# A change to a kernel

A Trainium2 kernel in Tile for eight cores. Each change is traced through the code before it is run; then its result is given, and at the end why.

## The kernel

This version passes the check below.

~~~python
import numpy as np
import ml_dtypes
import concourse.bass as bass
import concourse.tile as tile
from concourse import mybir
BF = mybir.dt.bfloat16
F32 = mybir.dt.float32
ALU = mybir.AluOpType
AF = mybir.ActivationFunctionType
AX = mybir.AxisListType
EPS_LN = 1e-5
def input_shard_spec():
    return {"L0_attn_hidden_states": (("core_a", "core_b", "hbm"), None, None)}
def _consts():
    p = np.arange(128)[:, None]
    f = np.arange(128)[None, :]
    same = (p // 32) == (f // 32)
    cols = {}
    parts = []
    off = 0
    def add(name, a):
        nonlocal off
        full = np.zeros((128, a.shape[1]), np.float32)
        full[: a.shape[0]] = a
        cols[name] = (off, a.shape[0], a.shape[1])
        parts.append(full)
        off += a.shape[1]
    hs = ((p // 32) == np.arange(4)[None, :]).astype(np.float32)
    i32 = np.arange(32)[None, :]
    add("ident", (p == f).astype(np.float32))
    add("hsel", hs)
    add("negL", -(i32 < (p % 32)).astype(np.float32))
    add("r32", (i32 == (p % 32)).astype(np.float32))
    add("bd", same.astype(np.float32))
    add("maskP", ((p % 32) <= i32).astype(np.float32))
    add("negI", -(p == f).astype(np.float32))
    add("cent", (p == f) - same / 32.0)
    add("hsel32", hs / 32.0)
    add("cen128", (p == f) - np.full((128, 128), 1 / 128.0))
    add("avg", np.full((128, 128), 1 / 128.0))
    for pi in (0, 1, 3):
        for s in range(2):
            m = np.zeros((128, 32), np.float32)
            for h in range(4):
                m[h * 32:(h + 1) * 32, 8 * pi + 2 * h + s] = 1 / 32.0
            add(f"sel{pi}{s}", m)
    add("rep32", (np.arange(32)[:, None] == (f % 32)).astype(np.float32))
    add("ones", np.ones((1, 128), np.float32))
    return np.concatenate(parts, 1), cols
WARM = 7
def kernel(tc, ins, outs):
    nc = tc.nc
    g = {k.replace("L0_attn_", "a_").replace("L0_ffn_", "f_"): v[tuple(slice(None) for _ in v.shape)] for k, v in ins.items()}
    carr, ccols = _consts()
    ctab = nc.inline_tensor(carr.astype(ml_dtypes.bfloat16), name="ctab")
    CW = carr.shape[1]
    CA = 196
    V, S, P, T = nc.vector, nc.scalar, nc.gpsimd, nc.tensor
    LNEXP = "natural_log_exp_and_others"
    with tc.sbuf_pool(name="sb", bufs=1) as sb:
        ob = sb.tile([128, 2, 128], BF, name="ob")
        every = sb.tile([128, 8, 256], BF, name="every")
        with tc.manual_schedule():
            _body(tc, nc, g, ctab, ccols, CW, CA, V, S, P, T, LNEXP, sb, ob)
        with tc.collective(replica_groups=[list(range(8))], shared_outs=[every[:]], sems=1) as cc:
            (recv,) = cc.sems
            inc = cc.remote_dma_broadcast_einops(every[:], ob[:].rearrange("p t d -> p (t d)"), remote_sem=recv, repeat="R p f -> S p R f")
            cc.wait_inc(recv, inc, acquire=[every[:]])
        nc.sync.dma_start(out=outs[0].rearrange("r (p t) d -> p r (t d)", t=2), in_=every[:])
def _body(tc, nc, g, ctab, ccols, CW, CA, V, S, P, T, LNEXP, sb, ob):
    with tc.psum_pool(name="ps", bufs=1) as pp:
        def ps(shape, dt=F32):
            return pp.tile(shape, dt, name="ps", tag="ps", bufs=8)
        late = _attn(tc, nc, g, ctab, ccols, CW, CA, V, S, P, T, LNEXP, sb, ps)
        _tail(tc, nc, g, ctab, ccols, CW, CA, V, S, P, T, LNEXP, sb, ps, ob, late)
def _attn(tc, nc, g, ctab, ccols, CW, CA, V, S, P, T, LNEXP, sb, ps):
    def st(shape, dt, name, **k):
        return sb.tile(shape, dt, name=name, **k)
    def mm(out, lhsT, rhs, start=True, stop=True):
        T.matmul(out, lhsT, rhs, start=start, stop=stop, skip_group_check=True)
    xt = st([128, 2, 128], BF, "xt")
    ct = st([128, CW], BF, "ct")
    W3 = st([128, 3, 128], BF, "W3")
    cw = st([128, 3, 4], BF, "cw")
    wb = st([4, 128], BF, "wb")
    fw = st([128, 68], BF, "fw")
    P.memset(fw[:, 0:65:64], 0.0)
    gw1 = st([128, 2, 160], BF, "gw1")
    gw2 = st([16, 256], BF, "gw2")
    b1b = st([128, 2], BF, "b1b")
    row = st([1, 36], BF, "row")
    onw = st([32, 1], BF, "onw")
    wo = st([128, 128], BF, "wo")
    xp = st([128, 2, 128], BF, "xp")
    wg = st([128, 8], BF, "wg")
    w11 = st([128, 8, 256], BF, "w11")
    w12 = st([128, 8, 256], BF, "w12")
    w2 = st([128, 8, 2, 128], BF, "w2")
    S.dma_start(cw[:, 0, :], g["a_kconv_w"][:, :])
    S.dma_start(W3[:, 0, :], g["a_Wk"][:, :])
    D = nc.sync.dma_start
    D(xt[:], g["a_hidden_states"][0].rearrange("(t p) d -> p t d", p=128))
    D(ct[:, 0:CA], ctab[:, 0:CA])
    D(wb[:], g["a_Wb"][:, :])
    D(cw[:, 1, :], g["a_vconv_w"][:, :])
    D(W3[:, 1, :], g["a_Wv"][:, :])
    D(fw[:, 1:64], g["a_fir_long_w"].rearrange("h d k -> (h d) k"))
    D(fw[:, 65:68], g["a_fir_short_w"].rearrange("h d k -> (h d) k"))
    D(cw[:, 2, :], g["a_qconv_w"][:, :])
    D(W3[:, 2, :], g["a_Wq"][:, :])
    D(ct[:, CA:CW], ctab[:, CA:CW])
    D(row[:, 0:4], g["a_log_temp"].unsqueeze(0))
    D(row[:, 4:20], g["a_floor_raw"].rearrange("h p -> (h p)").unsqueeze(0))
    D(row[:, 20:36], g["a_base_bias"].rearrange("h p -> (h p)").unsqueeze(0))
    D(gw1[:], g["a_gate_w1"].rearrange("(a p) c -> p a c", p=128))
    D(gw2[:], g["a_gate_w2"][:, :])
    D(b1b[:], g["a_gate_b1"].rearrange("(a p) -> p a", p=128))
    D(onw[:], g["a_onorm_w"].unsqueeze(1))
    D(wo[:], g["a_Wo"][:, :])
    D(xp[:], g["a_hidden_states"][0].rearrange("(p t) d -> p t d", t=2))
    D(wg[:], g["f_Wg"][:, :])
    D(w11[:], g["f_W11"].rearrange("e h i -> h e i"))
    D(w12[:], g["f_W12"].rearrange("e h i -> h e i"))
    D(w2[:], g["f_W2"].rearrange("e (a p) h -> p e a h", p=128))
    def C(name):
        o, rows, w = ccols[name]
        return ct[0:rows, o:o + w]
    ident = C("ident")
    warm = st([128, 512], BF, "warm")
    V.memset(warm[:], 0.0)
    epsc = st([128, 2], F32, "epsc")
    P.memset(epsc[:, 0:1], EPS_LN)
    P.memset(epsc[:, 1:2], 1e-6)
    xnT = st([128, 3 + 256], BF, "xnT")
    PB = st([128, 4, 318], BF, "PB")
    vpad = PB[:, 3, :]
    vT = PB[:, 3, 62:318]
    P.memset(xnT[:, 0:3], 0.0)
    P.memset(PB[:, 3, 0:62], 0.0)
    km = st([128, 8, 128], BF, "km")
    PTx = st([128, 4, 2, 128], BF, "PTx")
    V.memset(km[:], 0.0)
    V.memset(PTx[:], 0.0)
    S.preload_act_table_set(LNEXP)
    wps = ps([128, 512])
    for i in range(WARM):
        mm(wps[:], warm[:, 0:128], warm[:])
    bs = st([128, 2, 6], F32, "bs")
    mv = st([128, 2, 2], F32, "mv")
    rs = st([128, 2], F32, "rs")
    for t in range(2):
        V.bn_stats(bs[:, t, :], xt[:, t, :])
    for t in range(2):
        V.bn_aggr(mv[:, t, :], bs[:, t, :])
    S.activation(rs[:], mv[:, :, 1], AF.Ln, bias=epsc[:, 0:1])
    S.activation(rs[:], rs[:], AF.Exp, scale=-0.5)
    xn = st([128, 2, 128], BF, "xn")
    for t in range(2):
        V.tensor_scalar(xn[:, t, :], xt[:, t, :], mv[:, t, 0:1], rs[:, t:t + 1], ALU.subtract, ALU.mult)
    dgs, wps3 = [], []
    def wtap_mm(j):
        wp = ps([128, 4, 128])
        mm(wp[:], W3[:, j, :], dgs[j][:])
        wps3.append(wp)
    def diag(j):
        dg = st([128, 4, 128], BF, f"dg{j}")
        P.affine_select(dg[:], cw[:, j, :].unsqueeze(2).to_broadcast([128, 4, 128]),
                        [[0, 4], [1, 128]], ALU.is_equal, 0.0, base=0, channel_multiplier=-1)
        dgs.append(dg)
    for j in range(3):
        diag(j)
    nh = st([128, 8], F32, "nh")
    P.memset(nh[:], -0.5)
    Vs = st([128, 4, 316], BF, "Vs")
    P.memset(Vs[:, :, 0:60], 0.0)
    M17 = st([128, 32, 17], BF, "M17")
    P.tensor_copy(M17[:], C("r32").unsqueeze(2).to_broadcast([128, 32, 17]))
    FW = st([128, 4, 17], BF, "FW")
    Wd = st([128, 4, 32, 17], BF, "Wd")
    wt = [st([128, 4, 128], BF, f"wt{j}") for j in range(3)]
    wtap_mm(0)
    S.copy(wt[0][:], wps3[0][:])
    S.preload_act_table_set("silu_and_others")
    tp = ps([128, 2, 128], BF)
    for t in range(2):
        T.transpose(tp[:, t, :], xn[:, t, :], ident)
    V.tensor_copy(xnT[:, 3:259], tp[:].rearrange("p t d -> p (t d)"))
    wtap_mm(1)
    V.tensor_copy(wt[1][:], wps3[1][:])
    flp = []
    def fwt():
        FWp = ps([128, 4, 17])
        for s in range(4):
            for h in range(4):
                mm(FWp[32 * s:32 * s + 32, h, :], ident[:, 32 * h:32 * h + 32], fw[:, s:s + 65:4], start=(h == 0))
        S.copy(FW[:], FWp[:])
    def fwd():
        for h in range(4):
            P.tensor_tensor(Wd[:, h], FW[:, h, :].unsqueeze(1).to_broadcast([128, 32, 17]), M17[:], ALU.mult)
    def vsh(x):
        vp = ps([128, 2, 256])
        for hh in range(2):
            h = 2 * x + hh
            for s in range(4):
                mm(vp[32 * s:32 * s + 32, hh, :], ident[:, 32 * h:32 * h + 32], vpad[:, 59 + s:315 + s], start=(hh == 0))
        S.copy(Vs[:, 2 * x:2 * x + 2, 60:316], vp[:])
    firq = list(range(17))
    def fill(n):
        if not flp:
            flp.append(ps([128, 2, 256]))
        fl = flp[0]
        for _ in range(n):
            if not firq:
                return
            m = firq.pop(0)
            for h in range(4):
                hs = slice(32 * h, 32 * h + 32)
                if m < 16:
                    mm(fl[hs, 1, :], Wd[:, h, :, m], Vs[:, h, 4 * m:4 * m + 256], start=(m == 0))
                else:
                    mm(fl[hs, 0, :], Wd[:, h, :, m], Vs[:, h, 60:316], start=False)
    def warmers(n):
        wps = ps([128, 512])
        for _ in range(n):
            mm(wps[:], warm[:, 0:128], warm[:])
    kT = st([128, 256], BF, "kT")
    qT = st([128, 256], BF, "qT")
    cps = []
    def conv(j):
        cp = ps([128, 256])
        for t in range(4):
            mm(cp[:], wt[j][:, t, :], xnT[:, t:t + 256], start=(t == 0), stop=(t == 3))
        cps.append(cp)
    conv(0)
    S.activation(kT[:], cps[0][:], AF.Silu)
    wbp = ps([128, 4], BF)
    wbT = st([128, 4], BF, "wbT")
    T.transpose(wbp[:], wb[:], ident[0:4, 0:4])
    V.tensor_copy(wbT[:], wbp[:])
    small = ps([128, 2, 2, 4])
    wtap_mm(2)
    for t in range(2):
        mm(small[:, 0, t, :], xnT[:, 3 + 128 * t:131 + 128 * t], wbT[:])
    conv(1)
    beta = st([128, 8], F32, "beta")
    S.activation(beta[:], small[:, 0].rearrange("p a b -> p (a b)"), AF.Tanh, scale=0.5)
    S.copy(wt[2][:], wps3[2][:])
    S.activation(vT, cps[1][:], AF.Silu)
    k2 = st([128, 256], BF, "k2")
    V.tensor_mul(k2[:], kT[:], kT[:])
    def gram(rhs):
        G = [ps([128, 2, 32]) for _ in range(4)]
        for t in range(2):
            for c in range(4):
                for h in range(4):
                    hs, cs = slice(32 * h, 32 * h + 32), slice(128 * t + 32 * c, 128 * t + 32 * c + 32)
                    mm(G[h][32 * c:32 * c + 32, t, :], kT[hs, cs], rhs[hs, cs])
        return G
    GQ = gram(kT)
    for t in range(2):
        mm(small[:, 1, t, :], k2[:, 128 * t:128 * t + 128], C("hsel"))
    ktp = ps([128, 2, 128], BF)
    for t in range(2):
        T.transpose(ktp[:, t, :], kT[:, 128 * t:128 * t + 128], ident)
    fwt()
    conv(2)
    S.activation(qT[:], cps[2][:], AF.Silu)
    S.preload_act_table_set(LNEXP)
    vtp = ps([128, 2, 128], BF)
    for t in range(2):
        T.transpose(vtp[:, t, :], vT[:, 128 * t:128 * t + 128], ident)
    V.tensor_scalar(beta[:], beta[:], 1.0, 0.5, ALU.add, ALU.mult)
    ske = st([128, 8], F32, "ske")
    V.tensor_scalar(ske[:], small[:, 1].rearrange("p a b -> p (a b)"), 1e-6, None, ALU.add)
    rk = st([128, 8], F32, "rk")
    P.tensor_tensor(rk[:], ske[:], nh[:], ALU.pow)
    fwd()
    dd = st([128, 8], F32, "dd")
    A1 = st([128, 4, 2, 32], F32, "A1")
    nL = C("negL").unsqueeze(1).to_broadcast([128, 2, 32])
    V.tensor_tensor(A1[:, 0], GQ[0][:], nL, ALU.mult)
    V.reciprocal(dd[:], ske[:])
    V.tensor_tensor(A1[:, 1], GQ[1][:], nL, ALU.mult)
    V.tensor_mul(dd[:], dd[:], beta[:])
    V.tensor_tensor(A1[:, 2], GQ[2][:], nL, ALU.mult)
    V.tensor_tensor(A1[:, 3], GQ[3][:], nL, ALU.mult)
    X = st([128, 4, 2, 96], BF, "X", tag="X", bufs=2)
    AT = st([128, 4, 2, 32], BF, "AT", tag="AT", bufs=2)
    ddb = dd[:].rearrange("p (t h) -> p h t", t=2).unsqueeze(3).to_broadcast([128, 4, 2, 32])
    rkb = rk[:].rearrange("p (t h) -> p h t", t=2).unsqueeze(3).to_broadcast([128, 4, 2, 32])
    V.tensor_tensor(X[:, :, :, 0:32], A1[:], ddb, ALU.mult)
    V.transpose(AT[:], X[:, :, :, 0:32])
    V.tensor_tensor(X[:, :, :, 64:96], ktp[:].rearrange("p t (h d) -> p h t d", h=4), ddb, ALU.mult)
    V.tensor_mul(rk[:], rk[:], beta[:])
    V.tensor_tensor(X[:, :, :, 32:64], vtp[:].rearrange("p t (h d) -> p h t d", h=4), rkb, ALU.mult)
    kt = st([128, 2, 128], BF, "kt")
    V.tensor_copy(kt[:], ktp[:])
    q2 = st([128, 256], BF, "q2")
    V.tensor_mul(q2[:], qT[:], qT[:])
    PQ = gram(qT)
    PT = st([128, 4, 2, 32], BF, "PT")
    for h in range(4):
        S.copy(PT[:, h], PQ[h][:])
    P.tensor_tensor(PT[:].rearrange("p h t d -> p (h t) d"), PT[:].rearrange("p h t d -> p (h t) d"),
                    C("maskP").unsqueeze(1).to_broadcast([128, 8, 32]), ALU.mult)
    for c in range(4):
        q = slice(32 * c, 32 * c + 32)
        P.tensor_copy(PTx[q, :, :, q], PT[q])
    rq = st([128, 256], F32, "rq")
    P4 = st([128, 2, 128, 4], BF, "P4")
    W = _gate_weights(tc, C, S, V, P, T, mm, ps, st, ident, gw1, gw2, b1b, row, onw, wo, xt, LNEXP)
    prods = st([128, 4, 4, 256], BF, "prods")
    paths = [PB[:, i, 62:318] for i in range(4)]
    P.tensor_mul(prods[:, 3, 3, :], paths[3], paths[3])
    for it in range(5):
        lo = 0 if it < 4 else 32
        SQ = []
        for x in range(2):
            sqt = ps([128, 2, 2, 96])
            hs = slice(2 * x, 2 * x + 2)
            for c in range(4):
                q = slice(32 * c, 32 * c + 32)
                mm(sqt[q, :, :, 32:96], ident[q, q], X[q, hs, :, 32:96], start=True, stop=False)
            for hh in range(2):
                for t in range(2):
                    for c in range(4):
                        q = slice(32 * c, 32 * c + 32)
                        mm(sqt[q, hh, t, lo:96], AT[q, 2 * x + hh, t, :], X[q, 2 * x + hh, t, lo:96], start=False)
            SQ.append(sqt)
        Xn = st([128, 4, 2, 96], BF, "X", tag="X", bufs=2)
        if it < 4:
            ATn = st([128, 4, 2, 32], BF, "AT", tag="AT", bufs=2)
            V.tensor_copy(Xn[:, 0:2, :, 0:32], SQ[0][:, :, :, 0:32])
            S.copy(Xn[:, 0:2, :, 32:96], SQ[0][:, :, :, 32:96])
            V.transpose(ATn[:, 0:2], Xn[:, 0:2, :, 0:32])
            S.copy(Xn[:, 2:4, :, 0:32], SQ[1][:, :, :, 0:32])
            q = slice(32 * it, 32 * it + 32)
            V.tensor_copy(km[q, it:8:4, :], kt[q, :, :])
            S.copy(Xn[:, 2:4, :, 32:96], SQ[1][:, :, :, 32:96])
            V.transpose(ATn[:, 2:4], Xn[:, 2:4, :, 0:32])
            AT = ATn
        else:
            V.tensor_copy(Xn[:, 0:2, :, 32:96], SQ[0][:, :, :, 32:96])
            S.copy(Xn[:, 2:4, :, 32:96], SQ[1][:, :, :, 32:96])
            fill(4)
        X = Xn
        if it == 0:
            sq = ps([128, 256])
            mm(sq[:], C("bd"), q2[:])
            vsh(0)
        elif it == 1:
            W["norms"](0)
            vsh(1)
        elif it == 2:
            S.activation(rq[:], sq[:], AF.Ln, bias=epsc[:, 1:2])
            S.activation(rq[:], rq[:], AF.Exp, scale=-0.5)
            W["norms"](1)
        elif it == 3:
            W["norms"](2)
            mps = [ps([128, 4, 128]) for _ in range(2)]
            for i in range(2):
                mm(mps[i][:], ident, C("negI").unsqueeze(1).to_broadcast([128, 4, 128]), start=True, stop=False)
            W["norms"](3)
            W["part"](2)
        if it == 4:
            W["part"](3)
        if it < 2:
            warmers(1)
        else:
            fill(2)
    MT = st([128, 8, 128], BF, "MT")
    Bp = ps([128, 8, 32])
    def U(h, t):
        return X[:, h, t, 32:64]
    def Wk(h, t):
        return X[:, h, t, 64:96]
    def bmm(c):
        for h in range(4):
            mm(Bp[32 * h:32 * h + 32, c, :], km[:, c, 32 * h:32 * h + 32], U(h, c // 4), start=(c == 0), stop=False)
    bmm(0)
    for t in range(2):
        for h in range(4):
            mm(mps[t][32 * h:32 * h + 32, :, 32 * h:32 * h + 32], Wk(h, t), km[:, 4 * t:4 * t + 4, 32 * h:32 * h + 32], start=False, stop=True)
        for c in range(max(1, 4 * t), min(4 * t + 4, 7)):
            bmm(c)
    fill(3)
    Sc = st([128, 8, 32], BF, "Sc")
    V.tensor_copy(Sc[:, 1, :], Bp[:, 0, :])
    S.mul(MT[:, 1, :], mps[0][:, 1, :], -1.0)
    S.mul(MT[:, 2:4, :], mps[0][:, 2:4, :], -1.0)
    S.mul(MT[:, 4:7, :], mps[1][:, 0:3, :], -1.0)
    S.preload_act_table_set("gelu_and_others")
    SBD = st([128, 8, 128], BF, "SBD")
    Qn = st([128, 256], BF, "Qn")
    def sbd(c):
        V.tensor_tensor(SBD[:, c, :].rearrange("p (h d) -> p h d", h=4), Sc[:, c, :].unsqueeze(1).to_broadcast([128, 4, 32]),
                        C("bd").rearrange("p (h d) -> p h d", h=4), ALU.mult)
    def intra(O, part):
        for t in range(2):
            for h in range(4):
                mm(O[32 * h:32 * h + 32, 128 * t:128 * t + 128], (U, Wk)[part](h, t), PTx[:, h, t, :], start=(t == 0), stop=False)
    s2s = {}
    def squared(src):
        cpx = ps([128, 256])
        mm(cpx[:], C("cent"), src)
        s2 = st([128, 256], BF, "s2", tag="s2", bufs=4)
        S.activation(s2[:], cpx[:], AF.Square)
        return s2
    def p4(i):
        pt_ = ps([128, 2, 128], BF)
        for t in range(2):
            T.transpose(pt_[:, t, :], paths[i][:, 128 * t:128 * t + 128], ident)
        return pt_
    def step(c):
        mm(Bp[:, c, :], MT[:, c, :], Sc[:, c, :], start=False, stop=True)
    def evac(c):
        V.tensor_copy(Sc[:, c + 1, :], Bp[:, c, :])
        sbd(c)
    step(1)
    fill(2)
    evac(1)
    step(2)
    Qp = ps([128, 256])
    intra(Qp, 1)
    evac(2)
    step(3)
    op = ps([128, 256])
    intra(op, 0)
    evac(3)
    fill(17)
    S.copy(PB[:, 0:2, 62:318], flp[0][:])
    V.tensor_tensor(Qn[:], qT[:], Qp[:], ALU.subtract)
    step(4)
    W["part"](0)
    evac(4)
    step(5)
    s2s[3] = squared(paths[3])
    s2s[1] = squared(paths[1])
    evac(5)
    s2s[0] = squared(paths[0])
    step(6)
    W["part"](1)
    for c in range(1, 6):
        mm(op[:, 32 * c:32 * c + 32], SBD[:, c, :], Qn[:, 32 * c:32 * c + 32], start=False)
    stp = ps([32, 256])
    for n, pi in enumerate((3, 1, 0)):
        mm(stp[:], C(f"sel{pi}0"), paths[pi], start=(n == 0), stop=False)
        mm(stp[:], C(f"sel{pi}1"), s2s[pi][:], start=False, stop=(n == 2))
    stt = st([32, 256], BF, "stt")
    evac(6)
    sbd(7)
    S.copy(stt[:], stp[:])
    for c in range(6, 8):
        mm(op[:, 32 * c:32 * c + 32], SBD[:, c, :], Qn[:, 32 * c:32 * c + 32], start=False)
    dT = paths[2]
    V.tensor_tensor(dT[:, 0:192], op[:, 0:192], rq[:, 0:192], ALU.mult)
    V.tensor_tensor(dT[:, 192:256], op[:, 192:256], rq[:, 192:256], ALU.mult)
    hps = [ps([128, 256]) for _ in range(2)]
    for a in range(2):
        cs = slice(128 * a, 128 * a + 128)
        mm(hps[a][:], W["w1x"][:, cs], xnT[:, 3:259], start=True, stop=False)
        mm(hps[a][:], W["w1s"][:, cs], stt[:], start=False, stop=False)
    p40 = p4(0)
    p41 = p4(1)
    S.copy(P4[:, :, :, 0], p40[:])
    S.copy(P4[:, :, :, 1], p41[:])
    return dict(locals())
def _tail(tc, nc, g, ctab, ccols, CW, CA, V, S, P, T, LNEXP, sb, ps, ob, L):
    st, mm, C, ident, W, paths, PB, dT, squared, s2s, xnT, P4, xp, epsc, wg, w11, w12, w2, stt, p40, p41, p4, warm, prods, hps, vtp = (
        L[k] for k in "st mm C ident W paths PB dT squared s2s xnT P4 xp epsc wg w11 w12 w2 stt p40 p41 p4 warm prods hps vtp".split())
    def warmers(n):
        wps = ps([128, 512])
        for _ in range(n):
            mm(wps[:], warm[:, 0:128], warm[:])
    s2d = squared(dT)
    for a in range(2):
        cs = slice(128 * a, 128 * a + 128)
        mm(hps[a][:], W["w1d"][:, 0, cs], dT, start=False, stop=False)
    p42 = p4(2)
    warmers(1)
    hmT = st([128, 2, 256], BF, "hmT")
    for a in range(2):
        cs = slice(128 * a, 128 * a + 128)
        mm(hps[a][:], W["w1d"][:, 1, cs], s2d[:], start=False, stop=True)
        S.activation(hmT[:, a, :], hps[a][:], AF.Gelu, bias=W["b1"][:, a:a + 1])
    S.preload_act_table_set(LNEXP)
    warmers(2)
    Gp = ps([128, 2, 4, 4, 4])
    def gmm(i, j):
        for t in range(2):
            for a, b in ({(i, j), (j, i)}):
                mm(Gp[:, t, a, b, :], prods[:, i, j, 128 * t:128 * t + 128], C("hsel32"))
    for i, j in ((0, 0), (0, 3)):
        P.tensor_mul(prods[:, i, j, :], paths[i], paths[j])
    P.tensor_mul(prods[:, 1, 3, :], paths[1], paths[3])
    V.tensor_tensor(prods[:, 2, :, :], PB[:, :, 62:318], dT.unsqueeze(1).to_broadcast([128, 4, 256]), ALU.mult)
    V.tensor_tensor(prods[:, 1, 0:2, :], PB[:, 0:2, 62:318], paths[1].unsqueeze(1).to_broadcast([128, 2, 256]), ALU.mult)
    V.tensor_copy(P4[:, :, :, 2], p42[:])
    S.copy(P4[:, :, :, 3], vtp[:])
    for i, j in ((3, 3), (0, 0), (0, 3), (2, 0), (2, 1), (2, 2), (2, 3)):
        gmm(i, j)
    lgp = ps([128, 2, 16])
    for t in range(2):
        mm(lgp[:, t, :], C("ones"), W["brow"][:], start=True, stop=False)
        for a in range(2):
            mm(lgp[:, t, :], hmT[:, a, 128 * t:128 * t + 128], W["w2T"][:, a, :], start=False, stop=(a == 1))
    for i, j in ((1, 0), (1, 1), (1, 3)):
        gmm(i, j)
    warmers(7)
    lgv = lgp[:].rearrange("p t (h k) -> p (t h) k", h=4)
    mx = st([128, 8], F32, "mx")
    V.tensor_reduce(mx[:], lgv, AX.X, ALU.max)
    lg = st([128, 8, 4], F32, "lg")
    V.tensor_tensor(lg[:], lgv, mx[:].unsqueeze(2).to_broadcast([128, 8, 4]), ALU.subtract)
    ex = st([128, 8, 4], F32, "ex")
    S.activation(ex[:], lg[:], AF.Exp)
    Gs_ = st([128, 2, 4, 4, 4], F32, "Gsb")
    V.tensor_scalar(Gs_[:], Gp[:], 1e-5, None, ALU.add)
    se = st([128, 8], F32, "se")
    V.reduce_sum(se[:], ex[:], axis=AX.X)
    fl = st([128, 8, 4], F32, "fl")
    V.tensor_tensor(fl[:], W["floor"][:].rearrange("p (h k) -> p h k", h=4).unsqueeze(1).to_broadcast([128, 2, 4, 4]),
                    se[:].unsqueeze(2).to_broadcast([128, 8, 4]), ALU.mult)
    w4 = st([128, 8, 4], F32, "w4")
    V.tensor_max(w4[:], ex[:], fl[:])
    ww = st([128, 8, 4, 4], F32, "ww")
    V.tensor_tensor(ww[:], w4[:].unsqueeze(2).to_broadcast([128, 8, 4, 4]), w4[:].unsqueeze(3).to_broadcast([128, 8, 4, 4]), ALU.mult)
    wwv = ww[:].rearrange("p (t h) i j -> p t (i j) h", t=2)
    wg_ = st([128, 8, 16], F32, "wgr")
    V.tensor_tensor(wg_[:].rearrange("p (t h) k -> p t k h", t=2), wwv, Gs_[:].rearrange("p t i j h -> p t (i j) h"), ALU.mult)
    ms = st([128, 8], F32, "ms")
    V.reduce_sum(ms[:], wg_[:], axis=AX.X)
    S.activation(ms[:], ms[:], AF.Ln)
    S.activation(ms[:], ms[:], AF.Exp, scale=-0.5)
    w4n = st([128, 8, 4], BF, "w4n")
    V.tensor_tensor(w4n[:], w4[:], ms[:].unsqueeze(2).to_broadcast([128, 8, 4]), ALU.mult)
    pr = st([128, 2, 128, 4], BF, "pr")
    ytp = [ps([128, 128]) for _ in range(2)]
    yacc = ps([128, 2, 128])
    xcp = [ps([128, 256]) for _ in range(2)]
    for x in xcp:
        mm(x[:], C("cen128"), W["xT"][:], start=True, stop=False)
    for t in range(2):
        mm(yacc[:, t, :], ident, xp[:, t, :], start=(t == 0), stop=False)
    ynT = st([128, 256], BF, "ynT")
    for t in range(2):
        V.tensor_tensor(pr[:, t].rearrange("p (h d) k -> p h d k", h=4), P4[:, t].rearrange("p (h d) k -> p h d k", h=4),
                        w4n[:, 4 * t:4 * t + 4, :].unsqueeze(2).to_broadcast([128, 4, 32, 4]), ALU.mult)
        for i in range(4):
            mm(ytp[t][:], pr[:, t, :, i], ident, start=(i == 0), stop=(i == 3))
        (S.copy if t == 0 else V.tensor_copy)(ynT[:, 128 * t:128 * t + 128], ytp[t][:])
    for x in xcp:
        mm(x[:], W["woTc"][:], ynT[:], start=False, stop=True)
    sqx = st([128, 256], BF, "sqx")
    S.activation(sqx[:], xcp[0][:], AF.Square)
    xhl = st([128, 2, 256], BF, "xhl")
    V.tensor_copy(xhl[:, 0, :], xcp[1][:])
    V.tensor_tensor(xhl[:, 1, :], xcp[1][:], xhl[:, 0, :], ALU.subtract)
    rlp = ps([128, 2, 8])
    vrp = ps([128, 258])
    mm(vrp[:, 0:256], C("avg"), sqx[:])
    for t in range(2):
        mm(vrp[:, 256 + t:257 + t], sqx[:, 128 * t:128 * t + 128], C("avg")[:, 0:1], start=False)
    for a in range(2):
        for t in range(2):
            mm(rlp[:, t, :], xhl[:, a, 128 * t:128 * t + 128], wg[:], start=(a == 0 and t == 0), stop=(a == 1))
    for t in range(2):
        mm(yacc[:, t, :], ynT[:, t:256:2], W["woT"][:], start=False, stop=False)
    warmers(3)
    rsr = st([128, 258], F32, "rsr")
    S.activation(rsr[:], vrp[:], AF.Ln, bias=epsc[:, 0:1])
    S.activation(rsr[:], rsr[:], AF.Exp, scale=-0.5)
    rst = rsr[:, 256:258]
    top = st([128, 2, 8], F32, "top")
    for t in range(2):
        V.max(top[:, t, :], rlp[:, t, :])
    rl = st([128, 2, 8], F32, "rl")
    V.tensor_tensor(rl[:], rlp[:], top[:, :, 0:1].to_broadcast([128, 2, 8]), ALU.subtract)
    rm = st([128, 2, 8], F32, "rm")
    V.tensor_tensor(rm[:], rlp[:], top[:, :, 1:2].to_broadcast([128, 2, 8]), ALU.is_ge)
    re_ = st([128, 2, 8], F32, "re")
    for t in range(2):
        S.activation(re_[:, t, :], rl[:, t, :], AF.Exp, scale=rst[:, t:t + 1])
    S.preload_act_table_set("silu_and_others")
    xmT = st([128, 256], BF, "xmT")
    V.tensor_tensor(xmT[:], xcp[1][:], rsr[:, 0:256], ALU.mult)
    rem = st([128, 2, 8], F32, "rem")
    rz = st([128, 2], F32, "rz")
    rd = st([128, 2], F32, "rd")
    sc = st([128, 2, 8], BF, "sc")
    V.tensor_tensor(rem[:], re_[:], rm[:], ALU.mult)
    V.reduce_sum(rz[:], re_[:], axis=AX.X)
    V.reduce_sum(rd[:], rem[:], axis=AX.X)
    V.scalar_tensor_tensor(rd[:], rz[:], 1e-8, rd[:], ALU.mult, ALU.add)
    V.reciprocal(rd[:], rd[:])
    V.tensor_tensor(sc[:], rem[:], rd[:].unsqueeze(2).to_broadcast([128, 2, 8]), ALU.mult)
    xs = st([128, 8, 256], BF, "xs")
    sgs = {}
    def gate(e):
        gpx = ps([128, 2, 256])
        for a in range(2):
            mm(gpx[:, a, :], w11[:, e, 128 * a:128 * a + 128], xmT[:])
        sg = st([128, 2, 256], BF, "sg", tag="sg", bufs=8)
        S.activation(sg[:], gpx[:], AF.Silu)
        sgs[e] = sg
    def srep(e):
        sbp = ps([128, 2, 256])
        for j in range(2):
            for t in range(2):
                mm(sbp[:, j, 128 * t:128 * t + 128], sc[:, t, e + j:e + j + 1].to_broadcast([128, 128]), ident)
        return sbp
    def xscale(e, sbp):
        V.tensor_tensor(xs[:, e:e + 2, :], xmT[:].unsqueeze(1).to_broadcast([128, 2, 256]), sbp[:], ALU.mult)
    ffs = {}
    vps = {}
    def value(e):
        vpx = ps([128, 2, 256])
        for a in range(2):
            mm(vpx[:, a, :], w12[:, e, 128 * a:128 * a + 128], xs[:, e, :])
        vps[e] = vpx
    def prod(e, pool=False):
        ff = st([128, 2, 256], BF, "ff", tag="ff", bufs=8)
        if pool:
            vb = st([128, 2, 256], BF, "vb", tag="vb", bufs=2)
            S.copy(vb[:], vps[e][:])
            P.tensor_mul(ff[:], sgs[e][:], vb[:])
        else:
            V.tensor_tensor(ff[:], sgs[e][:], vps[e][:], ALU.mult)
        ffs[e] = ff
    def down(e, last=False):
        for t in range(2):
            for a in range(2):
                mm(yacc[:, t, :], ffs[e][:, a, t:256:2], w2[:, e, a, :], start=False, stop=(last and a == 1))
    gate(0)
    gate(1)
    s01 = srep(0)
    s67 = srep(6)
    sb67 = st([128, 2, 256], BF, "sb67")
    S.copy(sb67[:], s67[:])
    P.tensor_tensor(xs[:, 6:8, :], sb67[:], xmT[:].unsqueeze(1).to_broadcast([128, 2, 256]), ALU.mult)
    s23 = srep(2)
    xscale(0, s01)
    gate(2)
    xscale(2, s23)
    value(1)
    value(0)
    gate(3)
    prod(1, pool=True)
    prod(0)
    s45 = srep(4)
    value(2)
    gate(4)
    xscale(4, s45)
    prod(2)
    value(3)
    down(0)
    gate(5)
    value(4)
    prod(3)
    prod(4, pool=True)
    down(2)
    value(5)
    gate(6)
    prod(5)
    down(3)
    value(6)
    gate(7)
    prod(6)
    down(1)
    down(5)
    value(7)
    prod(7)
    down(6)
    down(4)
    down(7, last=True)
    V.tensor_copy(ob[:, 0, :], yacc[:, 0, :])
    S.copy(ob[:, 1, :], yacc[:, 1, :])
def _gate_weights(tc, C, S, V, P, T, mm, ps, st, ident, gw1, gw2, b1b, row, onw, wo, xt, LNEXP):
    W = {}
    W["w1x"] = st([128, 256], BF, "w1x")
    W["w1s"] = st([32, 256], BF, "w1s")
    W["w1d"] = st([128, 2, 256], BF, "w1d")
    W["w2T"] = st([128, 2, 16], BF, "w2T")
    W["b1"] = st([128, 2], F32, "b1")
    W["woT"] = st([128, 128], BF, "woT")
    W["woTc"] = st([128, 128], BF, "woTc")
    W["xT"] = st([128, 256], BF, "xT")
    W["wgf"] = st([128, 8], F32, "wgf")
    W["floor"] = st([128, 16], F32, "floor")
    W["brow"] = st([1, 16], BF, "brow")
    onr = st([128, 1], F32, "onr")
    rt = st([128, 4], F32, "rt")
    P.tensor_copy(W["b1"][:], b1b[:])
    wrep = st([128, 2, 2, 4, 32], BF, "wrep")
    for a in range(2):
        for s in range(2):
            P.tensor_copy(wrep[:, a, s, :, :], gw1[:, a, 144 + s:152:2].unsqueeze(2).to_broadcast([128, 4, 32]))
    gp = st([128, 20], F32, "gp")
    ab = st([128, 20], F32, "ab")
    def norms(i):
        if i == 0:
            rp = ps([128, 20])
            mm(rp[:], C("ones"), row[:, 0:20])
            S.copy(gp[:, 0:4], rp[:, 0:4])
            S.mul(gp[:, 4:20], rp[:, 4:20], -1.0)
        elif i == 1:
            S.activation(ab[:], gp[:], AF.Abs)
            S.activation(ab[:], ab[:], AF.Exp, scale=-1.0)
        elif i == 2:
            S.activation(ab[:], ab[:], AF.Ln, bias=1.0)
            V.scalar_tensor_tensor(gp[:], gp[:], 0.0, ab[:], ALU.max, ALU.add)
            S.activation(W["floor"][:], gp[:, 4:20], AF.Exp, scale=-1.0)
        else:
            V.tensor_scalar(W["floor"][:], W["floor"][:], 0.05, None, ALU.mult)
            V.tensor_scalar(rt[:], gp[:, 0:4], 1e-4, None, ALU.add)
            V.reciprocal(rt[:], rt[:])
    def part(i):
        if i == 0:
            w1p = ps([128, 2, 128], BF)
            for a in range(2):
                T.transpose(w1p[:, a, :], gw1[:, a, 0:128], ident)
            S.copy(W["w1x"][:], w1p[:].rearrange("p a b -> p (a b)"))
            w1q = ps([32, 2, 128], BF)
            for a in range(2):
                T.transpose(w1q[:, a, :], gw1[:, a, 128:160], ident)
            S.copy(W["w1s"][:], w1q[:].rearrange("p a b -> p (a b)"))
        elif i == 1:
            wdp = ps([128, 2, 256])
            for a in range(2):
                for s in range(2):
                    mm(wdp[:, s, 128 * a:128 * a + 128], wrep[:, a, s, :, :], ident)
            S.mul(W["w1d"][:], wdp[:], 1.0 / 32.0)
        elif i == 2:
            w2p = ps([128, 2, 16], BF)
            for a in range(2):
                T.transpose(w2p[:, a, :], gw2[:, 128 * a:128 * a + 128], ident[0:16, 0:16])
            V.tensor_tensor(W["w2T"][:].rearrange("p a (h k) -> p a h k", h=4), w2p[:].rearrange("p a (h k) -> p a h k", h=4),
                            rt[:].unsqueeze(1).unsqueeze(3).to_broadcast([128, 2, 4, 4]), ALU.mult)
            V.tensor_tensor(W["brow"][:].rearrange("p (h k) -> p h k", h=4), row[:, 20:36].rearrange("p (h k) -> p h k", h=4),
                            rt[0:1, :].unsqueeze(2).to_broadcast([1, 4, 4]), ALU.mult)
            onp = ps([128, 1])
            mm(onp[:], C("rep32"), onw[:])
            V.tensor_copy(onr[:], onp[:])
            xtp = ps([128, 2, 128], BF)
            for t in range(2):
                T.transpose(xtp[:, t, :], xt[:, t, :], ident)
            S.copy(W["xT"][:], xtp[:].rearrange("p t d -> p (t d)"))
        else:
            wop = ps([128, 2, 128])
            mm(wop[:, 0, :], wo[:], ident)
            mm(wop[:, 1, :], wo[:], C("cen128"))
            S.activation(W["woT"][:], wop[:, 0, :], AF.Copy, scale=onr[:])
            S.activation(W["woTc"][:], wop[:, 1, :], AF.Copy, scale=onr[:])
    W["norms"] = norms
    W["part"] = part
    return W
~~~

## The check

Each version is built for the chip and then run in the instruction-level simulator with its race detector on. The run must end, and the outputs must be finite and agree with the reference within bounds. A version can fail by a data race, a semaphore race, a deadlock, NaN or inf, wrong values, a read of memory that it has not written, or a refusal by the build. The simulator fills memory that was never written with NaN and refuses most reads of bytes that still belong to an earlier tile. Tile gives a tile its slot at its first write; tiles of one tag take their slots in the order in which the code first writes them, while other ready work may be reordered; a deadlock over slots is found when the kernel is built.

## Change 1, to the kernel above

~~~diff
--- before.py
+++ after.py
@@ -97,20 +97,20 @@
     w12 = st([128, 8, 256], BF, "w12")
     w2 = st([128, 8, 2, 128], BF, "w2")
     S.dma_start(cw[:, 0, :], g["a_kconv_w"][:, :])
-    S.dma_start(W3[:, 0, :], g["a_Wk"][:, :])
+    S.dma_start(cw[:, 1, :], g["a_vconv_w"][:, :])
+    P.dma_start(row[:, 0:4], g["a_log_temp"].unsqueeze(0))
+    P.dma_start(row[:, 4:20], g["a_floor_raw"].rearrange("h p -> (h p)").unsqueeze(0))
     D = nc.sync.dma_start
     D(xt[:], g["a_hidden_states"][0].rearrange("(t p) d -> p t d", p=128))
+    D(W3[:, 0, :], g["a_Wk"][:, :])
     D(ct[:, 0:CA], ctab[:, 0:CA])
+    D(W3[:, 1, :], g["a_Wv"][:, :])
     D(wb[:], g["a_Wb"][:, :])
-    D(cw[:, 1, :], g["a_vconv_w"][:, :])
-    D(W3[:, 1, :], g["a_Wv"][:, :])
+    D(cw[:, 2, :], g["a_qconv_w"][:, :])
+    D(W3[:, 2, :], g["a_Wq"][:, :])
     D(fw[:, 1:64], g["a_fir_long_w"].rearrange("h d k -> (h d) k"))
     D(fw[:, 65:68], g["a_fir_short_w"].rearrange("h d k -> (h d) k"))
-    D(cw[:, 2, :], g["a_qconv_w"][:, :])
-    D(W3[:, 2, :], g["a_Wq"][:, :])
     D(ct[:, CA:CW], ctab[:, CA:CW])
-    D(row[:, 0:4], g["a_log_temp"].unsqueeze(0))
-    D(row[:, 4:20], g["a_floor_raw"].rearrange("h p -> (h p)").unsqueeze(0))
     D(row[:, 20:36], g["a_base_bias"].rearrange("h p -> (h p)").unsqueeze(0))
     D(gw1[:], g["a_gate_w1"].rearrange("(a p) c -> p a c", p=128))
     D(gw2[:], g["a_gate_w2"][:, :])
@@ -128,6 +128,8 @@
     ident = C("ident")
     warm = st([128, 512], BF, "warm")
     V.memset(warm[:], 0.0)
+    one1 = st([1, 128], F32, "one1")
+    P.memset(one1[:], 1.0)
     epsc = st([128, 2], F32, "epsc")
     P.memset(epsc[:, 0:1], EPS_LN)
     P.memset(epsc[:, 1:2], 1e-6)
@@ -152,8 +154,15 @@
         V.bn_stats(bs[:, t, :], xt[:, t, :])
     for t in range(2):
         V.bn_aggr(mv[:, t, :], bs[:, t, :])
+    gr = st([1, 20], F32, "gr")
+    ga = st([1, 20], F32, "ga")
+    P.tensor_copy(gr[:, 0:4], row[:, 0:4])
+    P.tensor_scalar(gr[:, 4:20], row[:, 4:20], -1.0, None, ALU.mult)
     S.activation(rs[:], mv[:, :, 1], AF.Ln, bias=epsc[:, 0:1])
+    S.activation(ga[:], gr[:], AF.Abs)
     S.activation(rs[:], rs[:], AF.Exp, scale=-0.5)
+    S.activation(ga[:], ga[:], AF.Exp, scale=-1.0)
+    S.activation(ga[:], ga[:], AF.Ln, bias=1.0)
     xn = st([128, 2, 128], BF, "xn")
     for t in range(2):
         V.tensor_scalar(xn[:, t, :], xt[:, t, :], mv[:, t, 0:1], rs[:, t:t + 1], ALU.subtract, ALU.mult)
@@ -180,6 +189,8 @@
     wt = [st([128, 4, 128], BF, f"wt{j}") for j in range(3)]
     wtap_mm(0)
     S.copy(wt[0][:], wps3[0][:])
+    V.scalar_tensor_tensor(gr[:], gr[:], 0.0, ga[:], ALU.max, ALU.add)
+    S.activation(gr[:, 4:20], gr[:, 4:20], AF.Exp, scale=-1.0)
     S.preload_act_table_set("silu_and_others")
     tp = ps([128, 2, 128], BF)
     for t in range(2):
@@ -187,6 +198,9 @@
     V.tensor_copy(xnT[:, 3:259], tp[:].rearrange("p t d -> p (t d)"))
     wtap_mm(1)
     V.tensor_copy(wt[1][:], wps3[1][:])
+    V.tensor_scalar(gr[:, 4:20], gr[:, 4:20], 0.05, None, ALU.mult)
+    V.tensor_scalar(gr[:, 0:4], gr[:, 0:4], 1e-4, None, ALU.add)
+    V.reciprocal(gr[:, 0:4], gr[:, 0:4])
     flp = []
     def fwt():
         FWp = ps([128, 4, 17])
@@ -194,9 +208,8 @@
             for h in range(4):
                 mm(FWp[32 * s:32 * s + 32, h, :], ident[:, 32 * h:32 * h + 32], fw[:, s:s + 65:4], start=(h == 0))
         S.copy(FW[:], FWp[:])
-    def fwd():
-        for h in range(4):
-            P.tensor_tensor(Wd[:, h], FW[:, h, :].unsqueeze(1).to_broadcast([128, 32, 17]), M17[:], ALU.mult)
+    def fwd(h, E):
+        E.tensor_tensor(Wd[:, h], FW[:, h, :].unsqueeze(1).to_broadcast([128, 32, 17]), M17[:], ALU.mult)
     def vsh(x):
         vp = ps([128, 2, 256])
         for hh in range(2):
@@ -265,25 +278,23 @@
     fwt()
     conv(2)
     S.activation(qT[:], cps[2][:], AF.Silu)
-    S.preload_act_table_set(LNEXP)
     vtp = ps([128, 2, 128], BF)
     for t in range(2):
         T.transpose(vtp[:, t, :], vT[:, 128 * t:128 * t + 128], ident)
     V.tensor_scalar(beta[:], beta[:], 1.0, 0.5, ALU.add, ALU.mult)
+    A1 = st([128, 4, 2, 32], F32, "A1")
+    nL = C("negL").unsqueeze(1).to_broadcast([128, 2, 32])
+    for h in range(4):
+        V.tensor_tensor(A1[:, h], GQ[h][:], nL, ALU.mult)
     ske = st([128, 8], F32, "ske")
     V.tensor_scalar(ske[:], small[:, 1].rearrange("p a b -> p (a b)"), 1e-6, None, ALU.add)
     rk = st([128, 8], F32, "rk")
     P.tensor_tensor(rk[:], ske[:], nh[:], ALU.pow)
-    fwd()
+    fwd(2, P)
+    fwd(3, P)
     dd = st([128, 8], F32, "dd")
-    A1 = st([128, 4, 2, 32], F32, "A1")
-    nL = C("negL").unsqueeze(1).to_broadcast([128, 2, 32])
-    V.tensor_tensor(A1[:, 0], GQ[0][:], nL, ALU.mult)
     V.reciprocal(dd[:], ske[:])
-    V.tensor_tensor(A1[:, 1], GQ[1][:], nL, ALU.mult)
     V.tensor_mul(dd[:], dd[:], beta[:])
-    V.tensor_tensor(A1[:, 2], GQ[2][:], nL, ALU.mult)
-    V.tensor_tensor(A1[:, 3], GQ[3][:], nL, ALU.mult)
     X = st([128, 4, 2, 96], BF, "X", tag="X", bufs=2)
     AT = st([128, 4, 2, 32], BF, "AT", tag="AT", bufs=2)
     ddb = dd[:].rearrange("p (t h) -> p h t", t=2).unsqueeze(3).to_broadcast([128, 4, 2, 32])
@@ -297,6 +308,9 @@
     V.tensor_copy(kt[:], ktp[:])
     q2 = st([128, 256], BF, "q2")
     V.tensor_mul(q2[:], qT[:], qT[:])
+    fwd(0, V)
+    vsh(0)
+    vsh(1)
     PQ = gram(qT)
     PT = st([128, 4, 2, 32], BF, "PT")
     for h in range(4):
@@ -307,8 +321,10 @@
         q = slice(32 * c, 32 * c + 32)
         P.tensor_copy(PTx[q, :, :, q], PT[q])
     rq = st([128, 256], F32, "rq")
+    sqe = st([128, 8], F32, "sqe")
+    rqh = st([128, 2, 8], BF, "rqh")
     P4 = st([128, 2, 128, 4], BF, "P4")
-    W = _gate_weights(tc, C, S, V, P, T, mm, ps, st, ident, gw1, gw2, b1b, row, onw, wo, xt, LNEXP)
+    W = _gate_weights(tc, C, S, V, P, T, mm, ps, st, ident, gw1, gw2, b1b, row, onw, wo, xt, one1, gr)
     prods = st([128, 4, 4, 256], BF, "prods")
     paths = [PB[:, i, 62:318] for i in range(4)]
     P.tensor_mul(prods[:, 3, 3, :], paths[3], paths[3])
@@ -345,28 +361,24 @@
             fill(4)
         X = Xn
         if it == 0:
-            sq = ps([128, 256])
-            mm(sq[:], C("bd"), q2[:])
-            vsh(0)
+            sq = ps([128, 2, 4])
+            for t in range(2):
+                mm(sq[:, t, :], q2[:, 128 * t:128 * t + 128], C("hsel"))
+            V.tensor_scalar(sqe[:], sq[:].rearrange("p a b -> p (a b)"), 1e-6, None, ALU.add)
+            P.tensor_tensor(sqe[:], sqe[:], nh[:], ALU.pow)
+            P.tensor_copy(rqh[:, 0, :], sqe[:])
+            P.tensor_tensor(rqh[:, 1, :], sqe[:], rqh[:, 0, :], ALU.subtract)
         elif it == 1:
-            W["norms"](0)
-            vsh(1)
-        elif it == 2:
-            S.activation(rq[:], sq[:], AF.Ln, bias=epsc[:, 1:2])
-            S.activation(rq[:], rq[:], AF.Exp, scale=-0.5)
-            W["norms"](1)
+            W["norms"]()
+            fwd(1, V)
         elif it == 3:
-            W["norms"](2)
+            W["part"](2)
             mps = [ps([128, 4, 128]) for _ in range(2)]
             for i in range(2):
                 mm(mps[i][:], ident, C("negI").unsqueeze(1).to_broadcast([128, 4, 128]), start=True, stop=False)
-            W["norms"](3)
-            W["part"](2)
-        if it == 4:
+        elif it == 4:
             W["part"](3)
-        if it < 2:
-            warmers(1)
-        else:
+        if it in (2, 4):
             fill(2)
     MT = st([128, 8, 128], BF, "MT")
     Bp = ps([128, 8, 32])
@@ -384,11 +396,16 @@
         for c in range(max(1, 4 * t), min(4 * t + 4, 7)):
             bmm(c)
     fill(3)
+    rqp = ps([128, 256])
+    for t in range(2):
+        for a in range(2):
+            mm(rqp[:, 128 * t:128 * t + 128], rqh[:, a, 4 * t:4 * t + 4].unsqueeze(2).to_broadcast([128, 4, 32]), ident, start=(t == 0 and a == 0))
     Sc = st([128, 8, 32], BF, "Sc")
     V.tensor_copy(Sc[:, 1, :], Bp[:, 0, :])
     S.mul(MT[:, 1, :], mps[0][:, 1, :], -1.0)
     S.mul(MT[:, 2:4, :], mps[0][:, 2:4, :], -1.0)
     S.mul(MT[:, 4:7, :], mps[1][:, 0:3, :], -1.0)
+    S.copy(rq[:], rqp[:])
     S.preload_act_table_set("gelu_and_others")
     SBD = st([128, 8, 128], BF, "SBD")
     Qn = st([128, 256], BF, "Qn")
@@ -415,8 +432,10 @@
         mm(Bp[:, c, :], MT[:, c, :], Sc[:, c, :], start=False, stop=True)
     def evac(c):
         V.tensor_copy(Sc[:, c + 1, :], Bp[:, c, :])
-        sbd(c)
+        if c < 6:
+            sbd(c + 1)
     step(1)
+    sbd(1)
     fill(2)
     evac(1)
     step(2)
@@ -440,51 +459,46 @@
     s2s[0] = squared(paths[0])
     step(6)
     W["part"](1)
-    for c in range(1, 6):
+    for c in range(1, 7):
+        if c == 6:
+            evac(6)
         mm(op[:, 32 * c:32 * c + 32], SBD[:, c, :], Qn[:, 32 * c:32 * c + 32], start=False)
+    for h in range(4):
+        hs = slice(32 * h, 32 * h + 32)
+        mm(op[hs, 224:256], Sc[hs, 7, :], Qn[hs, 224:256], start=False)
+    dT = paths[2]
+    V.tensor_tensor(dT, op[:], rq[:], ALU.mult)
     stp = ps([32, 256])
     for n, pi in enumerate((3, 1, 0)):
         mm(stp[:], C(f"sel{pi}0"), paths[pi], start=(n == 0), stop=False)
         mm(stp[:], C(f"sel{pi}1"), s2s[pi][:], start=False, stop=(n == 2))
     stt = st([32, 256], BF, "stt")
-    evac(6)
-    sbd(7)
     S.copy(stt[:], stp[:])
-    for c in range(6, 8):
-        mm(op[:, 32 * c:32 * c + 32], SBD[:, c, :], Qn[:, 32 * c:32 * c + 32], start=False)
-    dT = paths[2]
-    V.tensor_tensor(dT[:, 0:192], op[:, 0:192], rq[:, 0:192], ALU.mult)
-    V.tensor_tensor(dT[:, 192:256], op[:, 192:256], rq[:, 192:256], ALU.mult)
+    s2d = squared(dT)
     hps = [ps([128, 256]) for _ in range(2)]
     for a in range(2):
         cs = slice(128 * a, 128 * a + 128)
         mm(hps[a][:], W["w1x"][:, cs], xnT[:, 3:259], start=True, stop=False)
+        mm(hps[a][:], W["w1d"][:, 0, cs], dT, start=False, stop=False)
         mm(hps[a][:], W["w1s"][:, cs], stt[:], start=False, stop=False)
-    p40 = p4(0)
-    p41 = p4(1)
-    S.copy(P4[:, :, :, 0], p40[:])
-    S.copy(P4[:, :, :, 1], p41[:])
     return dict(locals())
 def _tail(tc, nc, g, ctab, ccols, CW, CA, V, S, P, T, LNEXP, sb, ps, ob, L):
-    st, mm, C, ident, W, paths, PB, dT, squared, s2s, xnT, P4, xp, epsc, wg, w11, w12, w2, stt, p40, p41, p4, warm, prods, hps, vtp = (
-        L[k] for k in "st mm C ident W paths PB dT squared s2s xnT P4 xp epsc wg w11 w12 w2 stt p40 p41 p4 warm prods hps vtp".split())
+    st, mm, C, ident, W, paths, PB, dT, squared, s2d, P4, xp, epsc, wg, w11, w12, w2, p4, warm, prods, hps, vtp = (
+        L[k] for k in "st mm C ident W paths PB dT squared s2d P4 xp epsc wg w11 w12 w2 p4 warm prods hps vtp".split())
     def warmers(n):
         wps = ps([128, 512])
         for _ in range(n):
             mm(wps[:], warm[:, 0:128], warm[:])
-    s2d = squared(dT)
-    for a in range(2):
-        cs = slice(128 * a, 128 * a + 128)
-        mm(hps[a][:], W["w1d"][:, 0, cs], dT, start=False, stop=False)
+    p40 = p4(0)
+    S.copy(P4[:, :, :, 0], p40[:])
+    p41 = p4(1)
     p42 = p4(2)
-    warmers(1)
     hmT = st([128, 2, 256], BF, "hmT")
     for a in range(2):
         cs = slice(128 * a, 128 * a + 128)
         mm(hps[a][:], W["w1d"][:, 1, cs], s2d[:], start=False, stop=True)
         S.activation(hmT[:, a, :], hps[a][:], AF.Gelu, bias=W["b1"][:, a:a + 1])
     S.preload_act_table_set(LNEXP)
-    warmers(2)
     Gp = ps([128, 2, 4, 4, 4])
     def gmm(i, j):
         for t in range(2):
@@ -496,7 +510,8 @@
     V.tensor_tensor(prods[:, 2, :, :], PB[:, :, 62:318], dT.unsqueeze(1).to_broadcast([128, 4, 256]), ALU.mult)
     V.tensor_tensor(prods[:, 1, 0:2, :], PB[:, 0:2, 62:318], paths[1].unsqueeze(1).to_broadcast([128, 2, 256]), ALU.mult)
     V.tensor_copy(P4[:, :, :, 2], p42[:])
-    S.copy(P4[:, :, :, 3], vtp[:])
+    V.tensor_copy(P4[:, :, :, 3], vtp[:])
+    S.copy(P4[:, :, :, 1], p41[:])
     for i, j in ((3, 3), (0, 0), (0, 3), (2, 0), (2, 1), (2, 2), (2, 3)):
         gmm(i, j)
     lgp = ps([128, 2, 16])
@@ -506,7 +521,7 @@
             mm(lgp[:, t, :], hmT[:, a, 128 * t:128 * t + 128], W["w2T"][:, a, :], start=False, stop=(a == 1))
     for i, j in ((1, 0), (1, 1), (1, 3)):
         gmm(i, j)
-    warmers(7)
+    warmers(10)
     lgv = lgp[:].rearrange("p t (h k) -> p (t h) k", h=4)
     mx = st([128, 8], F32, "mx")
     V.tensor_reduce(mx[:], lgv, AX.X, ALU.max)
@@ -536,12 +551,12 @@
     V.tensor_tensor(w4n[:], w4[:], ms[:].unsqueeze(2).to_broadcast([128, 8, 4]), ALU.mult)
     pr = st([128, 2, 128, 4], BF, "pr")
     ytp = [ps([128, 128]) for _ in range(2)]
-    yacc = ps([128, 2, 128])
+    yacc = [ps([128, 128]) for _ in range(2)]
     xcp = [ps([128, 256]) for _ in range(2)]
     for x in xcp:
         mm(x[:], C("cen128"), W["xT"][:], start=True, stop=False)
     for t in range(2):
-        mm(yacc[:, t, :], ident, xp[:, t, :], start=(t == 0), stop=False)
+        mm(yacc[t][:], ident, xp[:, t, :], start=True, stop=False)
     ynT = st([128, 256], BF, "ynT")
     for t in range(2):
         V.tensor_tensor(pr[:, t].rearrange("p (h d) k -> p h d k", h=4), P4[:, t].rearrange("p (h d) k -> p h d k", h=4),
@@ -551,6 +566,7 @@
         (S.copy if t == 0 else V.tensor_copy)(ynT[:, 128 * t:128 * t + 128], ytp[t][:])
     for x in xcp:
         mm(x[:], W["woTc"][:], ynT[:], start=False, stop=True)
+    warmers(1)
     sqx = st([128, 256], BF, "sqx")
     S.activation(sqx[:], xcp[0][:], AF.Square)
     xhl = st([128, 2, 256], BF, "xhl")
@@ -565,7 +581,7 @@
         for t in range(2):
             mm(rlp[:, t, :], xhl[:, a, 128 * t:128 * t + 128], wg[:], start=(a == 0 and t == 0), stop=(a == 1))
     for t in range(2):
-        mm(yacc[:, t, :], ynT[:, t:256:2], W["woT"][:], start=False, stop=False)
+        mm(yacc[t][:], ynT[:, t:256:2], W["woT"][:], start=False, stop=False)
     warmers(3)
     rsr = st([128, 258], F32, "rsr")
     S.activation(rsr[:], vrp[:], AF.Ln, bias=epsc[:, 0:1])
@@ -630,7 +646,7 @@
     def down(e, last=False):
         for t in range(2):
             for a in range(2):
-                mm(yacc[:, t, :], ffs[e][:, a, t:256:2], w2[:, e, a, :], start=False, stop=(last and a == 1))
+                mm(yacc[t][:], ffs[e][:, a, t:256:2], w2[:, e, a, :], start=False, stop=(last and a == 1))
     gate(0)
     gate(1)
     s01 = srep(0)
@@ -673,9 +689,9 @@
     down(6)
     down(4)
     down(7, last=True)
-    V.tensor_copy(ob[:, 0, :], yacc[:, 0, :])
-    S.copy(ob[:, 1, :], yacc[:, 1, :])
-def _gate_weights(tc, C, S, V, P, T, mm, ps, st, ident, gw1, gw2, b1b, row, onw, wo, xt, LNEXP):
+    V.tensor_copy(ob[:, 0, :], yacc[0][:])
+    S.copy(ob[:, 1, :], yacc[1][:])
+def _gate_weights(tc, C, S, V, P, T, mm, ps, st, ident, gw1, gw2, b1b, row, onw, wo, xt, one1, gr):
     W = {}
     W["w1x"] = st([128, 256], BF, "w1x")
     W["w1s"] = st([32, 256], BF, "w1s")
@@ -695,25 +711,11 @@
     for a in range(2):
         for s in range(2):
             P.tensor_copy(wrep[:, a, s, :, :], gw1[:, a, 144 + s:152:2].unsqueeze(2).to_broadcast([128, 4, 32]))
-    gp = st([128, 20], F32, "gp")
-    ab = st([128, 20], F32, "ab")
-    def norms(i):
-        if i == 0:
-            rp = ps([128, 20])
-            mm(rp[:], C("ones"), row[:, 0:20])
-            S.copy(gp[:, 0:4], rp[:, 0:4])
-            S.mul(gp[:, 4:20], rp[:, 4:20], -1.0)
-        elif i == 1:
-            S.activation(ab[:], gp[:], AF.Abs)
-            S.activation(ab[:], ab[:], AF.Exp, scale=-1.0)
-        elif i == 2:
-            S.activation(ab[:], ab[:], AF.Ln, bias=1.0)
-            V.scalar_tensor_tensor(gp[:], gp[:], 0.0, ab[:], ALU.max, ALU.add)
-            S.activation(W["floor"][:], gp[:, 4:20], AF.Exp, scale=-1.0)
-        else:
-            V.tensor_scalar(W["floor"][:], W["floor"][:], 0.05, None, ALU.mult)
-            V.tensor_scalar(rt[:], gp[:, 0:4], 1e-4, None, ALU.add)
-            V.reciprocal(rt[:], rt[:])
+    def norms():
+        rp = ps([128, 20])
+        mm(rp[:], one1[:], gr[:])
+        S.copy(rt[:], rp[:, 0:4])
+        S.copy(W["floor"][:], rp[:, 4:20])
     def part(i):
         if i == 0:
             w1p = ps([128, 2, 128], BF)
~~~

### Trace

1. The diff, in its order.
- Loads: `cw[:, 1, :]` moves to the Scalar queue, `row[:, 0:4]` and `row[:, 4:20]` to GpSimd. The W3 and cw loads are reordered on sync.
- New SBUF tiles `one1`, `gr`, `ga`. Softplus and sigmoid of the 20 gate parameters now run on one partition, early.
- `fwd` takes a head and an engine. `A1` moves ahead of `ske`. The LNEXP preload after `qT` goes. `vsh` moves before `gram(qT)`.
- The q norm becomes `sq` [128,2,4], `sqe`, `rqh`, then a PE broadcast `rqp` copied to `rq`.
- The gate calls and the fills in the `it` loop change.
- `sbd` shifts by one step, and chunk 7 uses `Sc` directly. `s2d` and the `w1d` matmul move into `_attn`; p40/p41 move to the tail.
- `yacc` becomes two PSUM tiles. `norms` shrinks to one broadcast matmul.

2. Loads: is a slice lost or cast? cw 0 and 1 are on Scalar and cw 2 on sync; W3 0, 1 and 2 are on sync; row 0:4 and 4:20 are on GpSimd and 20:36 on sync. Every byte keeps a writer. The destinations and sources are unchanged, so no dtype differs. `CA` = 128+4+32+32 = 196 still covers `r32`, which `M17` reads.

3. Gate chain: who writes `gr` and `ga` before each read? `P.tensor_copy(gr[:, 0:4], ...)` and `P.tensor_scalar(gr[:, 4:20], ..., -1.0, ...)` fill all 20 columns from `row`. Scalar writes `ga` by Abs, Exp, Ln(1+x). Vector forms max(gr,0)+ga, and Scalar takes exp(-gr) on 4:20. Vector then multiplies by 0.05, adds 1e-4 to 0:4 and takes the reciprocal. The old `norms` did this arithmetic on 128 partitions: sigmoid(floor)*0.05 and 1/(softplus+1e-4). The values agree.

4. Can that chain close a wait cycle? GpSimd waits for its two DMAs before `affine_select`. Scalar's Abs waits for GpSimd, Vector's `scalar_tensor_tensor` for Scalar's Ln, and Scalar's last Exp for Vector. Each wait points to an instruction earlier in the code, so there is no cycle.

5. Tables: Abs, Exp and Ln now run before `preload_act_table_set("silu_and_others")`, hence under LNEXP. Does anything between `qT` and the gelu preload still want Ln or Exp? The `rq` Ln/Exp and the `norms` ones are removed; what remains is copies, `S.mul` and `AF.Copy`. The Trainium skill's ScalarE page says cheap functions such as copy are in every set. The tail preloads LNEXP before its Exp. Closed.

6. `norms`: `mm(rp[:], one1[:], gr[:])` has K=1, M=128, N=20, both operands fp32, and `one1` memset to 1.0. It gives `gr` on every partition. `rt` and `W["floor"]` are copied at it=1; `part(2)` reads `rt` at it=3. The call's trailing `one1, gr` matches the new signature.

7. FIR: are all four `Wd` heads and `Vs` halves written before the first `fill`? Heads 2, 3 (GpSimd) and 0 (Vector) precede the loop; head 1 is at it=1. `vsh(0)`, `vsh(1)` precede the loop, and `vT` was activated earlier. The first `fill` is at it=2. Counts: 2 at it=2, 4+2 at it=4, 3 after `bmm`, 2 after `step(1)`, total 13; `fill(17)` empties the remaining 4. m=0 still comes first with start, before m=16.

8. q norm: `sq[:, t, :]` is token by head, 1e-6 is added and pow takes -0.5 from `nh`. `rqh[:,0]` is the bf16 high part and `rqh[:,1]` the remainder. `rqp` for t=0: lhsT is `rqh[:, a, 0:4]` broadcast to 4x32=128 columns and rhs is ident, so out[(h d), n] = rqh[n, h]. Start is only at t=0,a=0: it clears the bank's bits, a=1 adds. At t=1,a=0 columns 128:256 have clear bits and overwrite, and a=1 adds. This is what the PSUM page of the Trainium skill states. `rq` is fully written by `S.copy` before `dT`.

9. State chain: `sbd(1)` reads `Sc[:,1]`, copied from `Bp[:,0]`. `evac(1)` writes Sc 2 and SBD 2; `evac(3)` writes Sc 4 and SBD 4; `evac(5)` writes Sc 6 and SBD 6. At c=6 `evac(6)` writes Sc 7 after `step(6)`, and the matmul uses SBD 6. Chunk 7: `mm(op[hs, 224:256], Sc[hs, 7, :], Qn[hs, 224:256])` gives sum over k of Sc[(h k), d]·Qn[(h k), n], as the block diagonal did.

10. Do these four matmuls collide? They come from row tiles 0/32/64/96 and write one bank. The Trainium skill's PSUM page puts the error at different row tiles in one bank × quadrant. Here head h writes only quadrant h, so no quadrant is shared between row tiles. The preceding chunk-6 matmul uses the full array and writes different columns on the same in-order engine. `op` has its bits set by `intra`, so chunk 7 adds.

11. PSUM slots, 8 of one tag, counting tiles whose last reader is later in code.
- At `vtp`: small, four GQ, ktp, vtp = 7.
- At PQ: vtp plus 4.
- At it=4: vtp, flp, two mps, two sqt, wop = 7.
- At `rqp`: vtp, flp, two mps, Bp, rqp = 6.
- Tail at `lgp`: vtp, p41 and p42 are freed by copies before it.
- Around `ytp`: two xcp, two yacc, two ytp = 6; a `warmers` tile needs only PE.
- At `rlp`: xcp[0] is read by sqx, leaving xcp[1], two yacc, vrp, rlp.
- Experts: at s67 two yacc, s01, s67 = 4; at gate(3) two yacc, two vpx and gpx = 5 with s23 drained.

No count reaches nine, and each freeing reader precedes the claimant in code.

12. Tail: the unpacked names `s2d`, `p4`, `hps`, `vtp` are locals of `_attn`. All four P4 planes are written before `pr`. `s2d` is the fourth of 4 "s2" buffers. `hps` gets w1x with start, w1d 0, w1s, then w1d 1: the old terms, reordered. Each `yacc[t]` starts once with the residual in its own bank, and Vector and Scalar then drain different banks.

13. Weighing: no missing writer, cycle or changed value was found. The riskiest new access is the per-head chunk-7 matmul group into `op`; it closes on `op[hs, 224:256]`, which keeps each row tile in its own quadrant. The next is `rqp`'s single start, closed by `start=(t == 0 and a == 0)`. The version is expected to pass.

Verdict before the run: it passes the check (chance of passing: 86 in 100).

### Result

The version was refused by the build.

~~~text
AssertionError: matmul: the stationary operand (lhsT) lowers to [[16, 128], [1, 4], [0, 32]], which must be a [K, M] pattern with exactly one free dimension (got 3 dims including the partition dim); slice or rearrange lhsT so its free dims merge (the compiler back end: "RHS AP can only have one free dimension")
~~~

## Trying a fix

The message refuses a stationary operand `[[16, 128], [1, 4], [0, 32]]`. This is the `rqp` matmul: a row of `rqh` has 2 x 8 = 16 elements, its four heads step by 1, and `unsqueeze(2).to_broadcast([128, 4, 32])` repeats each 32 times with step 0. Steps 1 and 0 cannot merge, so two free dims remain where one is allowed. The change's new PE broadcast set this off. A repair can store the repeats in SBUF. With `rqh` as [128, 2, 8, 32], a four-head slice has steps 32 and 1 and merges to 128 contiguous columns, as `wrep` already does. Widening the two existing GpSimd writes keeps the high/remainder split and the matmul count. The other new stationary operands, `one1`, `q2` and `Sc`, have one free dim.

~~~diff
--- before.py
+++ after.py
@@ -323,5 +323,5 @@
     rq = st([128, 256], F32, "rq")
     sqe = st([128, 8], F32, "sqe")
-    rqh = st([128, 2, 8], BF, "rqh")
+    rqh = st([128, 2, 8, 32], BF, "rqh")
     P4 = st([128, 2, 128, 4], BF, "P4")
     W = _gate_weights(tc, C, S, V, P, T, mm, ps, st, ident, gw1, gw2, b1b, row, onw, wo, xt, one1, gr)
@@ -367,6 +367,6 @@
             V.tensor_scalar(sqe[:], sq[:].rearrange("p a b -> p (a b)"), 1e-6, None, ALU.add)
             P.tensor_tensor(sqe[:], sqe[:], nh[:], ALU.pow)
-            P.tensor_copy(rqh[:, 0, :], sqe[:])
-            P.tensor_tensor(rqh[:, 1, :], sqe[:], rqh[:, 0, :], ALU.subtract)
+            P.tensor_copy(rqh[:, 0], sqe[:].unsqueeze(2).to_broadcast([128, 8, 32]))
+            P.tensor_tensor(rqh[:, 1], sqe[:].unsqueeze(2).to_broadcast([128, 8, 32]), rqh[:, 0], ALU.subtract)
         elif it == 1:
             W["norms"]()
@@ -400,5 +400,5 @@
     for t in range(2):
         for a in range(2):
-            mm(rqp[:, 128 * t:128 * t + 128], rqh[:, a, 4 * t:4 * t + 4].unsqueeze(2).to_broadcast([128, 4, 32]), ident, start=(t == 0 and a == 0))
+            mm(rqp[:, 128 * t:128 * t + 128], rqh[:, a, 4 * t:4 * t + 4, :], ident, start=(t == 0 and a == 0))
     Sc = st([128, 8, 32], BF, "Sc")
     V.tensor_copy(Sc[:, 1, :], Bp[:, 0, :])
~~~

Each lhsT slice becomes 128 adjacent bf16 columns, ordered head then d, so `rqp` receives the intended values. `rqh` grows from 32 to 1024 bytes per partition, and no PSUM tile is added. Both GpSimd writes precede the matmuls in code and keep each partition to itself. The remaining risk is a fault in code after `rqp` that the refusal hid; a recount of slots and of the names passed to `_tail` finds none. Chance of passing: 88 in 100.

The patched version passed the check.

The passing run confirms that storing the repeats in `rqh` satisfies the build, and that the rest of change 1, first checked here, holds in the simulator; the patched version was not run on a chip. The patch cures the fault for the check. It keeps the high and remainder parts and all four `rqp` matmuls. It gives up the small tile: each GpSimd write now covers 256 elements per partition instead of 8.

## Why change 1 failed

The rule comes from the build's message: a matmul's lhsT must be a [K, M] pattern with exactly one free dimension once it is lowered. Before the change the q norm was `mm(sq[:], C("bd"), q2[:])`. Its stationary operand is a plain slice of `ct` with 128 adjacent columns, so the head repeats were already stored in the constant table and no broadcast view reached lhsT.

On a chip. The build refuses this version, so no program exists and nothing reaches a chip.

The trace in hindsight. Step 8 went wrong. It wrote "lhsT is `rqh[:, a, 0:4]` broadcast to 4x32=128 columns" and checked the product and the accumulation, without testing whether the two free dimensions merge. The steps could be read from `unsqueeze(2).to_broadcast([128, 4, 32])`, which appends a zero step after a unit step.

The passing kernel hinted at the limit. Its broadcast lhsT in `srep`, `sc[:, t, e + j:e + j + 1].to_broadcast([128, 128])`, has one free dimension; `wrep[:, a, s, :, :]` has two that merge, since it was first materialised by `P.tensor_copy`. The two-dimensional zero-step broadcast `C("negI").unsqueeze(1).to_broadcast([128, 4, 128])` stands as the moving operand.

Step 13 called `rqp` a leading risk but closed it on the start flag alone. Step 10 stands: the kernel above already puts different row tiles into separate quadrants of one bank, in the `sqt` matmuls with `ident[q, q]`, and the patched version passes with the chunk-7 matmuls unchanged. Step 11 overcounts at it=4 by its own rule, harmlessly: both `sqt` tiles have had their last reader in code before `wop`, so five tiles are counted there and six at the second `sqt`.

To carry over. When a change feeds a broadcast or sliced view to a matmul as lhsT, write out its step and count pairs and check that the free dimensions merge into one; a correct column total is not enough.
